# A change to a kernel

A Trainium2 kernel in Tile. Each change is traced through the code before it is run; then its result is given, and at the end why.

## The inputs

From the reference program:

~~~python
kernel_name = 'mk_xattn_seq_d1_seqx_r2_d3dc25'
_drawn_inputs = setup_inputs
def setup_inputs(seed: int=0):
    np.random.seed(seed)
    _w = jnp.asarray
    def _rec_inputs():
        import jax
        import jax.numpy as jnp
        _rk = jax.random.key(seed)
        x = -0.0003929 + 0.9999 * jax.random.normal(jax.random.fold_in(_rk, 1), (8, 512, 1024), jnp.float32)
        _lenS = 512 - jax.random.randint(jax.random.fold_in(_rk, 7), (8,), 0, max(1, 512 // 4) + 1, jnp.int32)
        _lenS2 = 512 - jax.random.randint(jax.random.fold_in(_rk, 8), (8,), 0, max(1, 512 // 4) + 1, jnp.int32)
        _ctx_2048P = jax.random.normal(jax.random.fold_in(_rk, 11), (8, 16, 1024), jnp.float32)
        _ctx_2048c = jax.random.dirichlet(jax.random.fold_in(_rk, 511), 0.3 * jnp.ones((16,), jnp.float32), (8, 512))
        _ctx_2048t = jnp.einsum('bsk,bkd->bsd', _ctx_2048c, _ctx_2048P)
        _ctx_2048t = _ctx_2048t * jax.lax.rsqrt(jnp.mean(jnp.square(_ctx_2048t)) + 1e-12) * 0.953939
        ctx_2048 = 2.81802e-05 + 1.00001 * (_ctx_2048t + 0.3 * jax.random.normal(jax.random.fold_in(_rk, 611), (8, 512, 1024), jnp.float32))
        return (x, ctx_2048)
    x, ctx_2048 = _rec_inputs()
    def _L0_xattn_setup():
        import jax, jax.numpy as jnp
        import numpy as np
        B, C1, C2, N = (8, 512, 512, 1024)
        D = C2 // 8
        key = jax.random.key(seed)
        ks = jax.random.split(key, 8)
        s1 = 1.0 / np.sqrt(C1)
        s2 = 1.0 / np.sqrt(C2)
        return {'x1': jax.random.normal(ks[0], (B, C1, N), jnp.float32), 'x2': jax.random.normal(ks[1], (B, C2, N), jnp.float32), 'Wq': jax.random.uniform(ks[2], (D, C1), jnp.float32, -s1, s1), 'bq': jax.random.uniform(ks[3], (D,), jnp.float32, -s1, s1), 'Wk': jax.random.uniform(ks[4], (D, C2), jnp.float32, -s2, s2), 'bk': jax.random.uniform(ks[5], (D,), jnp.float32, -s2, s2), 'Wv': jax.random.uniform(ks[6], (C1, C2), jnp.float32, -s2, s2), 'bv': jax.random.uniform(ks[7], (C1,), jnp.float32, -s2, s2)}
    _L0_xattn_all = _L0_xattn_setup()
    _L0_xattn_in = {k: v for k, v in _L0_xattn_all.items() if k in ('Wq', 'bq', 'Wk', 'bk', 'Wv', 'bv')}
    del _L0_xattn_all
    return {'x': x, 'ctx_2048': ctx_2048, 'L0_xattn_Wq': _L0_xattn_in['Wq'], 'L0_xattn_bq': _L0_xattn_in['bq'], 'L0_xattn_Wk': _L0_xattn_in['Wk'], 'L0_xattn_bk': _L0_xattn_in['bk'], 'L0_xattn_Wv': _L0_xattn_in['Wv'], 'L0_xattn_bv': _L0_xattn_in['bv']}
def setup_inputs(seed=0):
    import zlib
    import numpy as np
    out = dict(_drawn_inputs(seed))
    spreads = {}
    factors = {'L0_xattn_bq': 2.746, 'L0_xattn_bk': 8.0}
    for name, (base, spread) in spreads.items():
        noise = np.random.default_rng([zlib.crc32(name.encode()), seed]).standard_normal(out[name].shape)
        drawn = base * np.exp(spread * noise) if base else spread * noise
        out[name] = jnp.asarray(drawn.astype(out[name].dtype))
    for name, factor in factors.items():
        out[name] = (out[name] * factor).astype(out[name].dtype)
    return out
~~~

## The kernel

This version passes the check below.

~~~python
from contextlib import ExitStack
import concourse.bass as bass
import concourse.tile as tile
from concourse import mybir
from concourse.bass import ts
from concourse.bass_isa import ReduceOp
from concourse._compat import with_exitstack
F32 = mybir.dt.float32
FR = mybir.dt.float32r
AF = mybir.ActivationFunctionType
ALU = mybir.AluOpType
AX = mybir.AxisListType
T = 4096.0
SPLIT = 1.0 - 2.0**-13
@with_exitstack
def kernel_body(
    ctx: ExitStack,
    tc: tile.TileContext,
    x1: bass.AP,
    x1T: bass.AP,
    x2: bass.AP,
    wqk: bass.AP,
    bqk: bass.AP,
    wvT: bass.AP,
    bv: bass.AP,
    outT: bass.AP,
):
    nc = tc.nc
    P = 128
    B, C, N = x1.shape
    D = wqk.shape[3]
    CT = C // P
    MT = N // P
    H = 512
    QN = 256
    lo, hi = slice(0, D), slice(D, 2 * D)
    const = ctx.enter_context(tc.tile_pool(name="const", bufs=1))
    sb = ctx.enter_context(tc.tile_pool(name="sb", bufs=1))
    dram = ctx.enter_context(tc.tile_pool(name="dram", bufs=2, space=bass.MemoryType.DRAM))
    ps_a = ctx.enter_context(tc.tile_pool(name="ps_a", bufs=3, space=bass.MemoryType.PSUM))
    ps_s = ctx.enter_context(tc.tile_pool(name="ps_s", bufs=1, space=bass.MemoryType.PSUM))
    wqk_sb = const.tile([P, 2, CT, D], F32, name="wqk_sb")
    bqk_sb = const.tile([P, 2], F32, name="bqk_sb")
    seed = const.tile([P, C], F32, name="bv_seed")
    w = {k: const.tile([P, CT, C], FR, name=f"w{k}") for k in "hld"}
    class Batch:
        def __init__(self, b):
            self.b = b
            self.x, self.c, self.v, self.raw, self.top = {}, {}, {}, {}, {}
            self.e, self.es, self.den, self.r, self.mx = {}, {}, {}, {}, {}
            self.X, self.Y, self.y, self.v4 = {}, {}, {}, {}
            self.xq = lambda h, c: self.x[h][:, c, :]
    def f32(t):
        return t.bitcast(F32)
    def load_x(s, x, *halves):
        for h in halves:
            s.x[h] = sb.tile([P, CT, H], F32, tag="x", name=f"x{s.b}_{x.tensor.name}_{h}", bufs=2)
            nc.sync.dma_start(s.x[h], x[s.b].rearrange("(t p) n -> p t n", p=P)[:, :, ts(h, H)])
    def project(s, which, x):
        ps = ps_s.tile([P, 2, H], F32, tag="sc", name=f"ps_{'qk'[which]}_{s.b}")[:, 0, :]
        for c in range(CT):
            for h, r in ((0, lo), (1, hi)):
                nc.tensor.matmul(
                    ps[r, :], wqk_sb[:, which, c, :], x(h, c), start=(c == 0), stop=(c == CT - 1)
                )
        return ps
    def queries(s):
        ps = project(s, 0, s.xq)
        s.q = sb.tile([P, N], F32, tag="q", name=f"q_{s.b}")
        for h, r in ((0, lo), (1, hi)):
            nc.scalar.activation(s.q[r, ts(h, H)], ps[r, :], AF.Identity, bias=bqk_sb[r, 0:1])
        for h, r, o in ((0, lo, hi), (1, hi, lo)):
            nc.sync.dma_start(s.q[o, ts(h, H)], s.q[r, ts(h, H)])
    def keys(s):
        ps = project(s, 1, lambda h, c: s.x[h][:, c, :])
        s.k = sb.tile([P, H], F32, tag="k", name=f"k_{s.b}")
        nc.scalar.activation(s.k, ps, AF.Identity, bias=bqk_sb[:, 1:2])
    def scores(s, Q, part):
        if part == 0:
            s.raw[Q] = sb.tile([P, MT, QN], F32, tag="raw", name=f"e_{s.b}_{Q}", bufs=3)
        ps = ps_s.tile([P, 2, H], F32, tag="sc", name=f"ps_s_{s.b}_{Q}_{part}")
        for z in range(2):
            i = 2 * part + z
            for g, r in ((0, lo), (1, hi)):
                nc.tensor.matmul(
                    ps[:, g, ts(z, QN)], s.k[r, ts(i, P)], s.q[r, ts(Q, QN)], start=True, stop=True,
                    skip_group_check=True,
                )
        to = s.raw[Q].rearrange("p (g i) n -> p g i n", g=2)[:, :, 2 * part : 2 * part + 2, :]
        nc.scalar.copy(to, ps.rearrange("p g (i n) -> p g i n", i=2))
    def highest(s, Q):
        r = s.raw[Q]
        f = sb.tile([P, 4, QN], F32, tag="fold", name=f"max_{s.b}_{Q}")
        nc.vector.tensor_tensor(f, r[:, 0:4, :], r[:, 4:8, :], ALU.max)
        nc.vector.tensor_tensor(f[:, 0:2, :], f[:, 0:2, :], f[:, 2:4, :], ALU.max)
        nc.vector.tensor_tensor(f[:, 0, :], f[:, 0, :], f[:, 1, :], ALU.max)
        s.top[Q] = sb.tile([P, QN], F32, tag="top", name=f"top_{s.b}_{Q}", bufs=2)
        nc.gpsimd.partition_all_reduce(s.top[Q], f[:, 0, :], P, ReduceOp.max)
    def unit(s, u):
        return s.raw[u // 2][:, :, ts(u % 2, P)]
    def lower(s, u):
        e = unit(s, u)
        top = s.top[u // 2][:, ts(u % 2, P)].unsqueeze(1).to_broadcast([P, MT, P])
        nc.vector.tensor_tensor(e, e, top, ALU.subtract)
    def exponential(s, u):
        e = unit(s, u)
        nc.scalar.activation(e, e, AF.Exp)
    def half_of(k, shape, name):
        return sb.tile(shape, FR, tag=f"k{k}", name=f"k{k}_{name}", bufs=5)
    def high(s, u):
        e = unit(s, u)
        s.e[u] = {"h": half_of("h", [P, MT, P], f"e{s.b}_{u}")}
        nc.scalar.activation(s.e[u]["h"], e, AF.Copy, scale=SPLIT)
    def rests(s, u):
        e, k = unit(s, u), s.e[u]
        k["l"] = half_of("l", [P, MT, P], f"e{s.b}_{u}")
        k["d"] = half_of("d", [P, MT, P], f"e{s.b}_{u}")
        nc.vector.tensor_tensor(k["l"], e, f32(k["h"]), ALU.subtract)
        nc.vector.scalar_tensor_tensor(k["d"], f32(k["l"]), -T, f32(k["h"]), ALU.mult, ALU.add)
    def begin_sum(s, Q):
        s.es[Q] = sb.tile([P, 4, QN], F32, tag="es", name=f"es_{s.b}_{Q}")
        nc.scalar.copy(s.es[Q], s.raw[Q][:, 0:4, :])
        nc.gpsimd.dma_start(s.es[Q], s.raw[Q][:, 4:8, :], accum_op=ALU.add)
    def total(s, Q):
        den = sb.tile([P, 4 * QN], F32, tag="den", name=f"den_{s.b}_{Q}")
        nc.gpsimd.partition_all_reduce(den, s.es[Q].rearrange("p g n -> p (g n)"), P, ReduceOp.add)
        row = dram.tile([1, 4 * QN], F32, tag="row", name=f"row_{s.b}_{Q}")
        nc.gpsimd.dma_start(row, den[0:1, :])
        few = sb.tile([P, 2, 4], F32, tag="few", name=f"few_{s.b}_{Q}", bufs=2)
        with nc.allow_non_contiguous_dma(reason="one row to a column"):
            for t in range(2):
                nc.gpsimd.dma_start(few[:, t, :], row.rearrange("o (g t p) -> t p (o g)", g=4, t=2)[t])
        s.den[Q] = few
    def shares(s, Q):
        r = sb.tile([P, 3, 2], F32, tag="r", name=f"r_{s.b}_{Q}", bufs=2)
        nc.vector.tensor_reduce(r[:, 0, :], s.den[Q], axis=AX.X, op=ALU.add)
        nc.vector.reciprocal(r[:, 0, :], r[:, 0, :])
        nc.vector.tensor_scalar_mul(r[:, 1, :], r[:, 0, :], 1.0 + 1.0 / T)
        nc.vector.tensor_scalar_mul(r[:, 2, :], r[:, 0, :], 1.0 / T)
        s.r[Q] = r
    def chunk(s, k):
        src = s.x[k // 2][:, :, ts(k % 2, QN)]
        p = {z: half_of(z, [P, CT, QN], f"x{s.b}_{k}") for z in "hld"}
        nc.scalar.activation(p["h"], src, AF.Copy, scale=SPLIT)
        s.c[k] = p
        def rest():
            nc.vector.tensor_tensor(p["l"], src, f32(p["h"]), ALU.subtract)
            nc.vector.scalar_tensor_tensor(p["d"], f32(p["l"]), -T, f32(p["h"]), ALU.mult, ALU.add)
        return rest
    def seed_x(s, j):
        s.X[j] = ps_a.tile([P, C], F32, tag="X", name=f"ps_vX_{s.b}_{j}")
        nc.scalar.copy(s.X[j], seed)
    def values(s, j):
        k, cols = s.c[j // 2], ts(j % 2, P)
        s.Y[j] = ps_a.tile([P, C], F32, tag="Y", name=f"ps_vY_{s.b}_{j}")
        for z, ps in (("d", s.Y[j]), ("h", s.X[j]), ("l", s.X[j])):
            for c in range(CT):
                nc.tensor.matmul(
                    ps, k[z][:, c, cols], w[z][:, c, :], start=(z == "d" and c == 0),
                    stop=(z != "h" and c == CT - 1), skip_group_check=True,
                )
        s.y[j] = sb.tile([P, C], F32, tag="y", name=f"vy_{s.b}_{j}", bufs=2)
        nc.scalar.copy(s.y[j], s.Y[j])
    def take_values(s, j):
        if j % 2 == 0:
            s.v4[j // 2] = sb.tile([P, 2, C], F32, tag="v4", name=f"v4_{s.b}_{j // 2}")
        nc.vector.scalar_tensor_tensor(s.v4[j // 2][:, j % 2, :], s.X[j], T + 1.0, s.y[j], ALU.mult, ALU.subtract)
    def high_values(s, p):
        s.v[p] = {z: sb.tile([P, 2, C], FR, tag=f"v{z}{p}", name=f"v{z}_{s.b}_{p}") for z in "hld"}
        nc.scalar.activation(s.v[p]["h"], s.v4[p], AF.Copy, scale=SPLIT / T)
    def rest_values(s, p):
        v = s.v[p]
        nc.vector.scalar_tensor_tensor(v["l"], f32(v["h"]), -T, s.v4[p], ALU.mult, ALU.add)
        nc.vector.tensor_tensor(v["d"], f32(v["h"]), f32(v["l"]), ALU.subtract)
    def results(s, u, hook=None):
        e = s.e[u]
        X = ps_a.tile([P, C], F32, tag="X", name=f"ps_oX_{s.b}_{u}")
        Y = ps_a.tile([P, C], F32, tag="Y", name=f"ps_oY_{s.b}_{u}")
        for m in range(MT):
            v = s.v[m // 2]
            for z, ps in (("d", Y), ("h", X), ("l", X)):
                nc.tensor.matmul(
                    ps, e[z][:, m, :], v[z][:, m % 2, :], start=(m == 0 and z != "l"),
                    stop=(m == MT - 1 and z != "h"), skip_group_check=True,
                )
            if m == MT // 2 - 1 and hook:
                hook()
        s.X[u], s.Y[u] = X, Y
    def take_results(s, u):
        r = s.r[u // 2]
        y = sb.tile([P, C], F32, tag="y", name=f"oy_{s.b}_{u}", bufs=2)
        nc.scalar.activation(y, s.Y[u], AF.Identity, scale=r[:, 2, u % 2 : u % 2 + 1])
        o = sb.tile([P, C], F32, tag="o", name=f"o_{s.b}_{u}", bufs=4)
        nc.vector.scalar_tensor_tensor(o, s.X[u], r[:, 1, u % 2 : u % 2 + 1], y, ALU.mult, ALU.subtract)
        nc.gpsimd.dma_start(o, x1T[s.b, ts(u, P), :], accum_op=ALU.add)
        nc.sync.dma_start(outT[s.b, ts(u, P), :], o)
    def split_weights():
        raw = sb.tile([P, CT, C], F32, tag="raw", name="w_raw", bufs=3)
        big = sb.tile([P, CT, C], F32, tag="raw", name="w_big", bufs=3)
        nc.sync.dma_start(raw, wvT)
        yield
        for z in (slice(0, 2), slice(2, 4)):
            nc.scalar.activation(w["h"][:, z], raw[:, z], AF.Copy, scale=SPLIT)
            nc.scalar.mul(big[:, z], raw[:, z], T)
            nc.vector.scalar_tensor_tensor(w["l"][:, z], f32(w["h"][:, z]), -T, big[:, z], ALU.mult, ALU.add)
            nc.vector.tensor_tensor(w["d"][:, z], f32(w["h"][:, z]), f32(w["l"][:, z]), ALU.subtract)
    def head(s):
        nc.scalar.dma_start(wqk_sb, wqk)
        nc.gpsimd.dma_start(bqk_sb, bqk)
        nc.gpsimd.dma_start(seed, bv.broadcast_to([P, C]))
        load_x(s, x2, 0, 1)
        weights = split_weights()
        next(weights)
        x1_sb = {}
        for h in range(2):
            for z in range(2):
                x1_sb[h, z] = t = sb.tile([P, 2, H], F32, tag=f"v{'hl'[z]}{2 + h}", name=f"x1_head_{h}{z}")
                nc.sync.dma_start(
                    t, x1[s.b, 2 * z * P : 2 * (z + 1) * P, ts(h, H)].rearrange("(t p) n -> p t n", p=P)
                )
        warm = const.tile([P, C], F32, name="warm")
        nc.vector.memset(warm, 0.0)
        for i in range(3):
            ps = ps_a.tile([P, C], F32, tag="X", name=f"ps_warm{i}")
            nc.tensor.matmul(ps, warm[:, 0:P], warm, start=True, stop=True)
        nc.scalar.activation(warm[:, 0:1], warm[:, 0:1], AF.Exp)
        rest = chunk(s, 0)
        rest()
        keys(s)
        for _ in weights:
            pass
        nc.scalar.mul(seed, seed, T / (T + 1.0))
        seed_x(s, 0)
        seed_x(s, 1)
        for k in (1, 2, 3):
            chunk(s, k)()
        s.xq = lambda h, c: x1_sb[h, c // 2][:, c % 2, :]
    def first_values(s, n):
        for j in range(MT):
            values(s, j)
            if j + 2 < MT:
                seed_x(s, j + 2)
            take_values(s, j)
            if j % 2:
                high_values(s, j // 2)
            if j == 2:
                queries(s)
            if j == 3:
                scores(s, 0, 0)
                scores(s, 0, 1)
                highest(s, 0)
            if j == 4:
                lower(s, 0)
                exponential(s, 0)
                high(s, 0)
                scores(s, 1, 0)
            if j == 5:
                lower(s, 1)
                exponential(s, 1)
                high(s, 1)
                rests(s, 0)
                scores(s, 1, 1)
                begin_sum(s, 0)
                load_x(n, x1, 0, 1)
            if j == 6:
                scores(s, 2, 0)
                highest(s, 1)
                rests(s, 1)
                total(s, 0)
            if j % 2:
                rest_values(s, j // 2)
        lower(s, 2)
        exponential(s, 2)
        high(s, 2)
    def later_values(s, n):
        rests(s, 0)
        for j in range(MT):
            values(s, j)
            if j in (2, 4):
                scores(s, 1, j // 2 - 1)
            if j == 6:
                scores(s, 2, 0)
            if j + 2 < MT:
                seed_x(s, j + 2)
            if j == 0:
                rest = chunk(s, 2)
            if j == 1:
                lower(s, 1)
                exponential(s, 1)
                high(s, 1)
            take_values(s, j)
            if j % 2:
                high_values(s, j // 2)
            if j == 0:
                rest()
            if j == 2:
                rest = chunk(s, 3)
                rest()
                begin_sum(s, 0)
            if j == 3:
                rests(s, 1)
            if j == 4:
                highest(s, 1)
                if n:
                    load_x(n, x1, 0, 1)
            if j == 5:
                lower(s, 2)
                exponential(s, 2)
                high(s, 2)
                total(s, 0)
            if j % 2:
                rest_values(s, j // 2)
    def all_results(s, n):
        for u in range(MT):
            hook = {0: lambda: scores(s, 2, 1), 1: lambda: scores(s, 3, 0), 2: lambda: scores(s, 3, 1)}
            if n:
                hook |= {3: lambda: queries(n), 5: lambda: keys(n), 6: lambda: scores(n, 0, 0), 7: lambda: scores(n, 0, 1)}
            results(s, u, hook.get(u))
            if u % 2 == 1 and u < 7:
                total(s, u // 2 + 1)
            if n and u == 3:
                load_x(n, x2, 0, 1)
            if u:
                take_results(s, u - 1)
            if n and u == 7:
                seed_x(n, 0)
                seed_x(n, 1)
            if n and u in (5, 6):
                rest = chunk(n, u - 5)
            if u + 2 < MT:
                rests(s, u + 2)
            if u in (0, 2):
                highest(s, u // 2 + 2)
            if u + 3 < MT:
                lower(s, u + 3)
                exponential(s, u + 3)
                high(s, u + 3)
                if u % 2 == 0:
                    begin_sum(s, u // 2 + 1)
            if n and u in (5, 6):
                rest()
            if u % 2 == 0:
                shares(s, u // 2)
        if n:
            highest(n, 0)
            lower(n, 0)
            exponential(n, 0)
            high(n, 0)
        take_results(s, MT - 1)
    states = [Batch(b) for b in range(B)] + [None]
    with tc.manual_schedule():
        head(states[0])
        for b in range(B):
            s, n = states[b : b + 2]
            (later_values if b else first_values)(s, n)
            all_results(s, n)
_OUT = (8, 1024, 512)
def kernel(x, ctx_2048, L0_xattn_Wq, L0_xattn_bq, L0_xattn_Wk, L0_xattn_bk, L0_xattn_Wv, L0_xattn_bv):
    import numpy as _np
    import concourse.bacc as _bacc
    import concourse.tile as _tile
    from concourse.bass_utils import run_bass_kernel_spmd as _run
    laid = {
        "x1": _np.asarray(x),
        "x1T": _np.asarray(x).transpose(0, 2, 1),
        "x2": _np.asarray(ctx_2048),
        "wqk": _np.stack([_np.asarray(L0_xattn_Wq), _np.asarray(L0_xattn_Wk)]).reshape(2, 64, 4, 128).transpose(3, 0, 2, 1),
        "bqk": _np.stack([_np.asarray(L0_xattn_bq), _np.asarray(L0_xattn_bk)] * 2).reshape(2, 2, 64).transpose(0, 2, 1).reshape(128, 2),
        "wvT": _np.asarray(L0_xattn_Wv).reshape(512, 4, 128).transpose(2, 1, 0),
        "bv": _np.asarray(L0_xattn_bv).reshape(1, 512),
    }
    nc = _bacc.Bacc("TRN2", target_bir_lowering=False, num_devices=1, dynamic_dma_scratch_size=8192)
    arrays, args = {}, []
    for name, a in laid.items():
        a = _np.ascontiguousarray(a)
        arrays[f"in_{name}_dram"] = a
        args.append(nc.dram_tensor(f"in_{name}_dram", a.shape, mybir.dt.from_np(a.dtype), kind="ExternalInput").ap())
    args.append(nc.dram_tensor("out_0_dram", _OUT, F32, kind="ExternalOutput").ap())
    with _tile.TileContext(nc) as tc:
        kernel_body(tc, *args)
    r = _run(nc, [arrays], core_ids=[0])
    return r.results[0]["out_0_dram"].transpose(0, 2, 1)
~~~

## The check

Each version is built for the chip and then run in the instruction-level simulator with its race detector on. The run must end, and the outputs must be finite and agree with the reference within bounds. A version can fail by a data race, a semaphore race, a deadlock, NaN or inf, wrong values, a read of memory that it has not written, or a refusal by the build. The simulator fills memory that was never written with NaN and refuses most reads of bytes that still belong to an earlier tile. Tile gives a tile its slot at its first write; tiles of one tag take their slots in the order in which the code first writes them, while other ready work may be reordered; a deadlock over slots is found when the kernel is built.

## Change 1, to the kernel above

~~~diff
--- before.py
+++ after.py
@@ -125,11 +125,11 @@
         den = sb.tile([P, 4 * QN], F32, tag="den", name=f"den_{s.b}_{Q}")
         nc.gpsimd.partition_all_reduce(den, s.es[Q].rearrange("p g n -> p (g n)"), P, ReduceOp.add)
         row = dram.tile([1, 4 * QN], F32, tag="row", name=f"row_{s.b}_{Q}")
-        nc.gpsimd.dma_start(row, den[0:1, :])
+        nc.sync.dma_start(row, den[0:1, :])
         few = sb.tile([P, 2, 4], F32, tag="few", name=f"few_{s.b}_{Q}", bufs=2)
         with nc.allow_non_contiguous_dma(reason="one row to a column"):
             for t in range(2):
-                nc.gpsimd.dma_start(few[:, t, :], row.rearrange("o (g t p) -> t p (o g)", g=4, t=2)[t])
+                nc.sync.dma_start(few[:, t, :], row.rearrange("o (g t p) -> t p (o g)", g=4, t=2)[t])
         s.den[Q] = few
     def shares(s, Q):
         r = sb.tile([P, 3, 2], F32, tag="r", name=f"r_{s.b}_{Q}", bufs=2)
@@ -159,9 +159,9 @@
                     ps, k[z][:, c, cols], w[z][:, c, :], start=(z == "d" and c == 0),
                     stop=(z != "h" and c == CT - 1), skip_group_check=True,
                 )
+    def take_values(s, j):
         s.y[j] = sb.tile([P, C], F32, tag="y", name=f"vy_{s.b}_{j}", bufs=2)
         nc.scalar.copy(s.y[j], s.Y[j])
-    def take_values(s, j):
         if j % 2 == 0:
             s.v4[j // 2] = sb.tile([P, 2, C], F32, tag="v4", name=f"v4_{s.b}_{j // 2}")
         nc.vector.scalar_tensor_tensor(s.v4[j // 2][:, j % 2, :], s.X[j], T + 1.0, s.y[j], ALU.mult, ALU.subtract)
@@ -172,7 +172,7 @@
         v = s.v[p]
         nc.vector.scalar_tensor_tensor(v["l"], f32(v["h"]), -T, s.v4[p], ALU.mult, ALU.add)
         nc.vector.tensor_tensor(v["d"], f32(v["h"]), f32(v["l"]), ALU.subtract)
-    def results(s, u, hook=None):
+    def results(s, u, hooks=None):
         e = s.e[u]
         X = ps_a.tile([P, C], F32, tag="X", name=f"ps_oX_{s.b}_{u}")
         Y = ps_a.tile([P, C], F32, tag="Y", name=f"ps_oY_{s.b}_{u}")
@@ -183,8 +183,8 @@
                     ps, e[z][:, m, :], v[z][:, m % 2, :], start=(m == 0 and z != "l"),
                     stop=(m == MT - 1 and z != "h"), skip_group_check=True,
                 )
-            if m == MT // 2 - 1 and hook:
-                hook()
+            if hooks and m in hooks:
+                hooks[m]()
         s.X[u], s.Y[u] = X, Y
     def take_results(s, u):
         r = s.r[u // 2]
@@ -235,6 +235,9 @@
         for k in (1, 2, 3):
             chunk(s, k)()
         s.xq = lambda h, c: x1_sb[h, c // 2][:, c % 2, :]
+    def soften(s, u):
+        lower(s, u)
+        exponential(s, u)
     def first_values(s, n):
         for j in range(MT):
             values(s, j)
@@ -250,13 +253,11 @@
                 scores(s, 0, 1)
                 highest(s, 0)
             if j == 4:
-                lower(s, 0)
-                exponential(s, 0)
+                soften(s, 0)
                 high(s, 0)
                 scores(s, 1, 0)
             if j == 5:
-                lower(s, 1)
-                exponential(s, 1)
+                soften(s, 1)
                 high(s, 1)
                 rests(s, 0)
                 scores(s, 1, 1)
@@ -266,93 +267,105 @@
                 scores(s, 2, 0)
                 highest(s, 1)
                 rests(s, 1)
+            if j == 7:
+                soften(s, 2)
+                high(s, 2)
+                soften(s, 3)
                 total(s, 0)
+                begin_sum(s, 1)
+                scores(s, 2, 1)
+                highest(s, 2)
             if j % 2:
                 rest_values(s, j // 2)
-        lower(s, 2)
-        exponential(s, 2)
-        high(s, 2)
-    def later_values(s, n):
-        rests(s, 0)
+    def later_values(s, n, p):
         for j in range(MT):
             values(s, j)
-            if j in (2, 4):
-                scores(s, 1, j // 2 - 1)
-            if j == 6:
-                scores(s, 2, 0)
+            if j in (3, 5):
+                scores(s, 2, j // 2 - 1)
+            if j == 0:
+                take_results(p, MT - 1)
+                if n:
+                    load_x(n, x1, 0, 1)
+                soften(s, 1)
+                highest(s, 1)
+            else:
+                take_values(s, j - 1)
             if j + 2 < MT:
                 seed_x(s, j + 2)
-            if j == 0:
-                rest = chunk(s, 2)
+            if j in (2, 4, 6):
+                high_values(s, j // 2 - 1)
             if j == 1:
-                lower(s, 1)
-                exponential(s, 1)
+                high(s, 0)
+                begin_sum(s, 0)
+            if j == 2:
+                rests(s, 0)
                 high(s, 1)
-            take_values(s, j)
-            if j % 2:
-                high_values(s, j // 2)
-            if j == 0:
-                rest()
-            if j == 2:
-                rest = chunk(s, 3)
-                rest()
-                begin_sum(s, 0)
-            if j == 3:
+                soften(s, 2)
+            if j in (2, 4, 6):
+                rest_values(s, j // 2 - 1)
+            if j == 4:
                 rests(s, 1)
-            if j == 4:
-                highest(s, 1)
-                if n:
-                    load_x(n, x1, 0, 1)
-            if j == 5:
-                lower(s, 2)
-                exponential(s, 2)
+                soften(s, 3)
                 high(s, 2)
                 total(s, 0)
-            if j % 2:
-                rest_values(s, j // 2)
+            if j == 5:
+                begin_sum(s, 1)
+            if j == 6:
+                highest(s, 2)
+        take_values(s, MT - 1)
+        high_values(s, 3)
+        rest_values(s, 3)
     def all_results(s, n):
         for u in range(MT):
-            hook = {0: lambda: scores(s, 2, 1), 1: lambda: scores(s, 3, 0), 2: lambda: scores(s, 3, 1)}
+            hooks = {0: {1: lambda: scores(s, 3, 0)}, 1: {3: lambda: scores(s, 3, 1)}}.get(u, {})
             if n:
-                hook |= {3: lambda: queries(n), 5: lambda: keys(n), 6: lambda: scores(n, 0, 0), 7: lambda: scores(n, 0, 1)}
-            results(s, u, hook.get(u))
+                hooks |= {
+                    0: {5: lambda: queries(n)},
+                    4: {3: lambda: keys(n)},
+                    5: {1: lambda: scores(n, 0, 0), 5: lambda: scores(n, 0, 1)},
+                    6: {3: lambda: scores(n, 1, 0)},
+                    7: {1: lambda: scores(n, 1, 1)},
+                }.get(u, {})
+            if u + 4 < MT:
+                lower(s, u + 4)
+            results(s, u, hooks)
+            if n and u == 0:
+                load_x(n, x2, 0, 1)
             if u % 2 == 1 and u < 7:
                 total(s, u // 2 + 1)
-            if n and u == 3:
-                load_x(n, x2, 0, 1)
             if u:
                 take_results(s, u - 1)
+            if 0 < u + 3 < MT:
+                high(s, u + 3)
+            if u + 4 < MT:
+                exponential(s, u + 4)
+            if u + 2 < MT:
+                rests(s, u + 2)
+            if n and u >= 4:
+                chunk(n, u - 4)()
+            if u == 1:
+                highest(s, 3)
+            if n and u == 6:
+                highest(n, 0)
             if n and u == 7:
                 seed_x(n, 0)
                 seed_x(n, 1)
-            if n and u in (5, 6):
-                rest = chunk(n, u - 5)
-            if u + 2 < MT:
-                rests(s, u + 2)
-            if u in (0, 2):
-                highest(s, u // 2 + 2)
-            if u + 3 < MT:
-                lower(s, u + 3)
-                exponential(s, u + 3)
-                high(s, u + 3)
-                if u % 2 == 0:
-                    begin_sum(s, u // 2 + 1)
-            if n and u in (5, 6):
-                rest()
+                soften(n, 0)
+            if u in (1, 3):
+                begin_sum(s, u // 2 + 2)
             if u % 2 == 0:
                 shares(s, u // 2)
-        if n:
-            highest(n, 0)
-            lower(n, 0)
-            exponential(n, 0)
-            high(n, 0)
-        take_results(s, MT - 1)
+        if not n:
+            take_results(s, MT - 1)
     states = [Batch(b) for b in range(B)] + [None]
     with tc.manual_schedule():
         head(states[0])
         for b in range(B):
             s, n = states[b : b + 2]
-            (later_values if b else first_values)(s, n)
+            if b:
+                later_values(s, n, states[b - 1])
+            else:
+                first_values(s, n)
             all_results(s, n)
 _OUT = (8, 1024, 512)
 def kernel(x, ctx_2048, L0_xattn_Wq, L0_xattn_bq, L0_xattn_Wk, L0_xattn_bk, L0_xattn_Wv, L0_xattn_bv):
~~~

### Trace

1. The hunks in order.
   - `total`: the `row` write and both `few` reads move from `nc.gpsimd` to `nc.sync`. Tags `den`, `row` and `few` keep their shapes.
   - `take_values`: the `s.y[j]` tile (tag `y`, bufs 2) and its scalar copy from `s.Y[j]` move out of `values`.
   - `results`: the single `hook` becomes a dict keyed by `m`.
   - `soften`: new, `lower` followed by `exponential`.
   - `first_values`: `soften(s, 2)`, `soften(s, 3)`, `total(s, 0)`, `begin_sum(s, 1)`, `scores(s, 2, 1)` and `highest(s, 2)` now fall at `j == 7`. Tags `raw`, `top`, `es`, `kh`.
   - `later_values`: takes `p`, the earlier batch, and shifts its `take_values` by one trip.
   - `all_results`: new hook places for scores, queries and keys, with `lower(s, u + 4)` ahead of `results`. Tags `q`, `k`, `sc`, `x`, `raw`, `kh/kl/kd`.
   - The main loop passes `states[b - 1]`.

2. `total`. Does the new queue still order the DRAM round trip? `row` is a Tile DRAM tile, written by one DMA and read by two, so the dependence is tracked and gets a wait. The Trainium skill's page on DMA says that two DMAs through one queue are not ordered and that the completion semaphore does the ordering; Tile emits that wait. All operands are F32, so no cast is asked of the sync queue, and `accum_op` stays on gpsimd. Closed.

3. `take_values`. Is `s.Y[j]` still held when the copy comes later? `Y` has 3 slots. In `first_values`, `values(s, j)` is followed by `take_values(s, j)` in the same trip. In `later_values`, trip j runs `values(s, j)` and then `take_values(s, j - 1)`, so at most Y[j-1] and Y[j] are live, plus the earlier batch's `Y[7]` at j = 0. For `X` at trip j = 0, the earlier batch's X[7] and the new X[0] and X[1] fill 3 slots. `take_results(p, 7)` precedes `seed_x(s, 2)`, so the slot frees first. Closed.

4. `first_values`, b = 0. Who writes `top[2]` and `raw[2]`? `scores(s, 2, 0)` at j = 6 and `scores(s, 2, 1)` at j = 7 fill `raw[2]`, then `highest(s, 2)` runs. The `raw` order is w_raw, w_big, raw0, raw1, raw2 over 3 slots, so raw1 takes w_raw's slot and raw2 takes w_big's. Both weight tiles are last read in `head`. `top[2]` takes the slot of `top[0]`, last read by `lower(s, 1)` at j = 5. `begin_sum(s, 1)` needs units 2 and 3 exponentiated, and both `soften` calls precede it. Its `es` slot (1 buf) follows `total(s, 0)`, which comes earlier in the same trip. Closed.

5. `kh`, 5 slots, b = 0. Chunks 0 to 3 take four, e0 the fifth. e1 at j = 5 takes chunk 0's, last read by `values(s, 1)`, and e2 at j = 7 takes chunk 1's, last read by `values(s, 3)`. Closed.

6. `all_results`, u = 0, b = 0. The base dict gives `{1: lambda: scores(s, 3, 0)}` and the `n` dict adds `{5: lambda: queries(n)}`. At u = 1 the base dict gives `{3: lambda: scores(s, 3, 1)}`. TensorE therefore receives:
   - u = 0, m = 1: `scores(0, 3, 0)`;
   - u = 0, m = 5: the projection of `queries(1)`;
   - u = 1, m = 3: `scores(0, 3, 1)`.
   `raw[3]` in the first takes raw0's slot, whose last readers, `rests(s, 1)` and `begin_sum(s, 0)`, were written earlier.

7. Is the slot of `q` free for batch 1 at m = 5? `s.q = sb.tile([P, N], F32, tag="q", name=f"q_{s.b}")` names no `bufs`, and `sb` is opened with `bufs=1`: one slot. `q_1` takes it at its first write, the scalar activation `nc.scalar.activation(s.q[r, ts(h, H)], ps[r, :], AF.Identity, ...)`. `q_0` must be released first, after all of its readers. Its readers include `s.q[r, ts(Q, QN)]` in `scores`, and the last is `scores(0, 3, 1)` at u = 1, m = 3, reading columns 768 to 1023. That call is written after `queries(1)`. In the version before the change, `queries(n)` sat at u = 3 and `scores(s, 3, 1)` at u = 2, so the last read came first.

8. Can `scores(0, 3, 1)` run ahead and free the slot? It opens with `ps = ps_s.tile([P, 2, H], F32, tag="sc", ...)`, where `ps_s` has `bufs=1`. The `sc` tile before it is `ps_q_1` from `project`. It is first written in code order, so `ps_q_1` holds the only slot. Its readers are the two activations that write `q_1`. The circle is:
   - the activations into `q_1` wait for the release of `q_0`;
   - that release waits for the matmuls of `scores(0, 3, 1)`;
   - those matmuls wait for the `sc` slot of `ps_q_1`;
   - that slot waits for the same activations.
   PSUM has no room that breaks this: `ps_a` has X and Y at 3 banks each, and one `sc` tile of 2 banks makes 8. The circle does not depend on timing, and under `tc.manual_schedule()` the code order leaves no other path. Reordering would not free it either, since tiles of one tag keep their order.

9. The remaining places, briefly. `keys(n)` at u = 4, m = 3 writes `k_1` into the single `k` slot after `scores(0, 3, 1)` at u = 1, which is in order by itself. `load_x(n, x2, 0, 1)` after `results(s, 0)` waits for the projection of `queries(1)`, which only reads `x`; the projection's matmuls themselves are not blocked. `scores(n, 0, 0)` at u = 5 takes raw1's slot, after `rests(s, 3)` and `begin_sum(s, 1)`. No separate fault appears there.

10. Weighing. Most moves keep their producers ahead of their readers. The placement of `queries(n)` at u = 0, m = 5 puts the next `q` ahead of the last read of the current one, with one slot for `q` and one for `sc`. This occurs in the first batch on every schedule, so the forecast is a slot deadlock found while the kernel is built.

Verdict before the run: it deadlocks (chance of passing: 4 in 100).

### Result

The version deadlocked.

~~~text
DeadlockException: Deadlock detected!
Tile q_1_467 (needed by I-468, InstActivation from kernel.py::71) is waiting for a slot of tag 'q' of pool 'sb' (bufs=1); all of that tag's slots are held by q_0_223.
Tile ps_s_0_3_1_509 (needed by I-510, InstMatmult from kernel.py::85) is waiting for a slot of tag 'sc' of pool 'ps_s' (bufs=1); all of that tag's slots are held by ps_q_1_458.
If the tiles on a line above must be live at the same time, raise bufs= for their tag or give some of them another tag.
  line 392, in kernel: with _tile.TileContext(nc) as tc:
~~~

## Trying a fix

Steps 7 and 8 found it. `q_1_467`, needed by I-468, is the next batch's query tile, kept out by `q_0_223`; `ps_s_0_3_1_509`, needed by I-510, is `scores(0, 3, 1)`, kept out by `ps_q_1_458`. The repair must write that last read before `queries(n)`.

~~~diff
--- before.py
+++ after.py
@@ -318,5 +318,5 @@
     def all_results(s, n):
         for u in range(MT):
-            hooks = {0: {1: lambda: scores(s, 3, 0)}, 1: {3: lambda: scores(s, 3, 1)}}.get(u, {})
+            hooks = {0: {1: lambda: scores(s, 3, 0), 3: lambda: scores(s, 3, 1)}}.get(u, {})
             if n:
                 hooks |= {
~~~

At u = 0 the order becomes `scores(s, 3, 0)`, `scores(s, 3, 1)`, `queries(n)` at m = 1, 3 and 5, so the last read of `q` precedes its successor. The projection also stays before `load_x(n, x2, 0, 1)` replaces the entries it reads. No tile is added; `raw[3]` was already opened at m = 1. The slot counts for `kh`, `kl`, `kd`, `X`, `top` and `es` close across a batch. A hidden race around the sync DMAs is the remaining risk. Chance of passing: 90 in 100.

The patched version passed the check.

The run confirms that writing `scores(s, 3, 1)` ahead of `queries(n)` removes the deadlock; the patched version was not run on a chip. It cures the fault for the check, giving up the change's place for those scores at u = 1. "The repair must write that last read before `queries(n)`" is too strong: a second `q` slot, if SBUF has room, would also break the circle. No other place needs mending.

## Why change 1 failed

The deciding rule is stated with the check: a tile gets its slot at its first write, and tiles of one tag are first written in code order. With one slot for `q` and one for `sc`, the last scores of a batch have to precede the next batch's queries, because both calls pass through `sc`.

In the first kernel `scores(s, 3, 1)` sat at u = 2 and `queries(n)` at u = 3, which protected both tags.

On a chip. The build stops while the instructions are being ordered, so no program exists and nothing reaches a chip.

The trace in hindsight. Steps 7 and 8 decided it and hold. Recounted: u = 0, m = 5 against u = 1, m = 3; columns 768 to 1023 for Q = 3; PSUM banks 3 + 3 + 2 = 8. All agree with the code. The result settles the question in step 8 whether `scores(0, 3, 1)` could run ahead: the build stopped with it waiting for `sc`. The closings of steps 2 to 5 and 9 were not fully tested by that result. The patched version leaves the code they treat unchanged apart from the place of `scores(s, 3, 1)`, and its pass agrees with them. No second fault showed.

To carry over. When a change moves the next batch's producer earlier among hooks, check for each one-slot tag whether the last read of the current tile is written before the first write of the next. Where it is not, ask whether that last read waits in turn for something that the waiting write holds up, here the only slot of `sc`; if it does, the circle is a deadlock.
